# A change to a kernel

A Trainium2 kernel in raw Bass. Each change is traced through the code before it is run; then its result is given, and at the end why.

## The inputs

From the reference program:

~~~python
kernel_name = 'mk_flamingo_gated_d1_seqx_r8_1c1614'
~~~

The reference program's inputs, by name, type and shape:

~~~text
x: float32 [64, 128, 128]
ctx_512: float32 [64, 77, 64]
g_xattn: float32 [1]
g_ffn: float32 [1]
L0_xattn_Wq: float32 [128, 128]
L0_xattn_bq: float32 [128]
L0_xattn_Wk: float32 [64, 128]
L0_xattn_bk: float32 [128]
L0_xattn_Wv: float32 [64, 128]
L0_xattn_bv: float32 [128]
L0_xattn_Wo: float32 [128, 128]
L0_xattn_bo: float32 [128]
L0_ffn_Wg: float32 [128, 8]
L0_ffn_bg: float32 [8]
L0_ffn_W1: float32 [8, 128, 512]
L0_ffn_b1: float32 [8, 512]
L0_ffn_W2: float32 [8, 512, 128]
L0_ffn_b2: float32 [8, 128]
~~~

## The kernel

This version passes the check below. Parts that the changes do not touch are left out, as marked.

~~~python
from contextlib import ExitStack
import concourse.bass as bass
from concourse import mybir
F32 = mybir.dt.float32
F32R = mybir.dt.float32r
F16 = mybir.dt.float16
BF16 = mybir.dt.bfloat16
I32 = mybir.dt.int32
ALU = mybir.AluOpType
ACT = mybir.ActivationFunctionType
AX = mybir.AxisListType
HEADS = 16
DK = 8
EPS = 1e-5
GH = 4
TERMS = 3
ROWS = TERMS * GH * DK
VW = 27
def at(eng, sem, value):
    if not isinstance(value, int) or value > 0:
        eng.wait_ge(sem, value)
def flamingo(nc, x, ctx_in, g_xattn, g_ffn, Wq, bq, Wk, bk, Wv, bv, Wo, bo, Wg, bg, W1, b1, W2, b2, out, STAGE=9):
    B, T, D = x.shape
    KV, DC = ctx_in.shape[1:]
    NG = HEADS // GH
    CB = 4
    LOADS = 8
    XB = B // LOADS
    GW = GH * KV
    HALF = HEADS // 2
    SCALE = float(1.0 / (DK ** 0.5))
    E, _, F = W1.shape
    FC = F // 128
    TILE = 256
    SUB = TILE // 128
    TILES = 2 * B * T // TILE + E
    O_B1 = F
    O_W2 = F + FC
    O_B2 = O_W2 + FC * D
    BUNDLE = O_B2 + D
    es = ExitStack()
    with es:
        routed = nc.dram_tensor("routed", (TILES * TILE, D), F32, kind="Internal").ap()
        expert_out = nc.dram_tensor("expert_out", (TILES * TILE, D), F32, kind="Internal").ap()
        def sb(name, shape, dt=F32):
            return es.enter_context(nc.sbuf_tensor(name, shape, dt))
        def ps(name, shape, dt=F32):
            return es.enter_context(nc.psum_tensor(name, shape, dt))
        def sem(name):
            return es.enter_context(nc.semaphore(name))
        ident = sb("ident", [128, 128])
# ... lines 52 to 60 left out
        xs = sb("xs", [T, B, D])
        mean = sb("mean", [T, B, 2])
        rstd = sb("rstd", [T, B])
        shift = sb("shift", [T, B])
        half_power = sb("half_power", [T, B])
        early_ctx = sb("early_ctx", [128, B * KV])
# ... lines 67 to 75 left out
        xn = sb("xn", [T, 2, D])
# ... lines 77 to 82 left out
        early_p = sb("early_p", [128, 2 * HEADS * T])
# ... lines 84 to 94 left out
        before = sb("before", [T, T], BF16)
# ... lines 96 to 101 left out
        weight = sb("weight", [T, B, 2])
# ... lines 103 to 105 left out
        slots = sb("slots", [T, B, 2], I32)
        ntile = sb("ntile", [T, E])
        ntile_i = sb("ntile_i", [T, E], I32)
        cum = sb("cum", [T, 2, E])
        first_row = sb("first_row", [T, E])
        tile_no = sb("tile_no", [1, TILES])
        reached = sb("reached", [1, TILES, E - 1])
        tile_f = sb("tile_f", [1, TILES])
        tile_expert = sb("tile_expert", [1, TILES], I32)
        zeros = sb("zeros", [128, SUB * D])
        slot_now = sb("slot_now", [T, 2, 2], I32)
        def part(space, start, *dims):
            size = 1
            for d in dims:
                size *= d
            view = space[:, start:start + size]
            if len(dims) == 2:
                return view.rearrange("p (a b) -> p a b", b=dims[1])
            return view.rearrange("p (a b c) -> p a b c", b=dims[1], c=dims[2])
        wbuf = part(early_ctx, 0, 2, BUNDLE)
        hT = part(early_ctx, 2 * BUNDLE, 2, FC, TILE)
        xg = part(early_p, 0, 2, SUB, D)
        xgT = part(early_p, 2 * TILE, 2, TILE)
        yb = part(early_p, 4 * TILE, 2, SUB, D)
        picked = part(early_p, 6 * TILE, 2, 2, D)
        result = part(early_p, 8 * TILE, 2, D)
        s_ps = ps("s_ps", [T, 2, 512])
        st_ps = ps("st_ps", [128, 2, 2, 512])
        av_ps = ps("av_ps", [T, 512])
        misc_ps = ps("misc_ps", [128, 512])
        const_made = sem("const_made")
        weights_in = sem("weights_in")
# ... lines 138 to 173 left out
        x2_done = sem("x2_done")
        xbo_done = sem("xbo_done")
        stored = sem("stored")
        chain = sem("chain")
        pool_passed = sem("pool_passed")
        dve_passed = sem("dve_passed")
        zeros_made = sem("zeros_made")
        wg_in = sem("wg_in")
        experts_in = sem("experts_in")
        stat2 = sem("stat2")
        rstd2 = sem("rstd2")
        xn2_done = sem("xn2_done")
        xn2T_ps = sem("xn2T_ps")
# ... lines 187 to 193 left out
        row_done = sem("row_done")
        scattered = [sem(f"scattered{u}") for u in range(2)]
        cleared = sem("cleared")
# ... lines 197 to 200 left out
        xgT_sb = sem("xgT_sb")
        h_ps = sem("h_ps")
        h_sb = sem("h_sb")
        y_ps = sem("y_ps")
        y_done = sem("y_done")
        y_out = [sem(f"y_out{u}") for u in range(2)]
        slot_done = sem("slot_done")
        gathered = [sem(f"gathered{u}") for u in range(2)]
        res_chain = sem("res_chain")
        res_done = sem("res_done")
        res_out = [sem(f"res_out{u}") for u in range(2)]
        block = es.enter_context(nc.Block())
        STATS_DONE = B // 4 * 9
        KEYS_CLEAR = 6 + 2 * TERMS
        ALL_CONSTS = 13 + 2 * TERMS + 3
        LAST = 6
        def steps(eng, step):
            for k in range(LAST):
                step(k, k % 2)
            with eng.Fori(0, (B - LAST) // 2) as i:
                for u in range(2):
                    step(i * 2 + (LAST + u), u)
            for k in range(B, B + LAST):
                step(k, k % 2)
        def tile_steps(eng, step):
            for k in range(4):
                step(k, k % 2)
            with eng.Fori(0, (TILES - 4) // 2) as i:
                for u in range(2):
                    step(i * 2 + (4 + u), u)
            for k in range(TILES, TILES + 2):
                step(k, k % 2)
        def has_tile(k, lag):
            return not isinstance(k, int) or 0 <= k - lag < TILES
        def has(k, lag):
            return not isinstance(k, int) or 0 <= k - lag < B
        @block.sync
        def _(sp):
            def load_ctx(c, u):
                if isinstance(c, int):
                    at(sp, const_made, 3)
                else:
                    sp.wait_ge(ctxT_ps, c - 1)
                src = ctx_in[c * CB:(c + 1) * CB] if isinstance(c, int) else ctx_in[bass.ds(c * CB, CB)]
                sp.dma_start(ctx_rows[:, u, :, 0:DC], src.rearrange("b p d -> p b d")).then_inc(ctx_in_u[u], 16)
# ... lines 246 to 255 left out
            for u in range(2):
                load_ctx(u, u)
            sp.wait_ge(const_made, KEYS_CLEAR)
            for t in range(TERMS):
                sp.dma_start(wk3[DC:DC + 1, :, 32 * t:32 * t + 32],
                             bk.rearrange("(a g i) -> a g i", a=1, g=NG)).then_inc(weights_in, 16)
            for n in range(LOADS):
                sp.dma_start(xs[:, n * XB:(n + 1) * XB, :],
                             x[n * XB:(n + 1) * XB].rearrange("b p d -> p b d")).then_inc(x_in[n], 16)
            with sp.Fori(0, B // CB // 2 - 1) as i:
                for u in range(2):
                    load_ctx(i * 2 + (u + 2), u)
            sp.wait_ge(zeros_made, 1)
            sp.dma_start(routed.rearrange("(i p s) d -> p i (s d)", p=128, s=SUB),
                         zeros[:, :].unsqueeze(1).broadcast_to([128, TILES, SUB * D])).then_inc(cleared, 16)
            if STAGE == 1:
                sp.wait_ge(x2_done, B)
                sp.dma_start(out.rearrange("b p d -> p b d"), xs[:, :, :]).then_inc(stored, 16)
                sp.wait_ge(stored, 16)
            sp.wait_ge(av_done, 2 * B)
            view = experts
# ... lines 277 to 280 left out
            for c in range(FC):
                sp.dma_start(view[:, :, O_W2 + c * D:O_W2 + (c + 1) * D],
                             W2[:, c * 128:(c + 1) * 128, :].rearrange("e p d -> p e d")).then_inc(experts_in, 16)
            sp.dma_start(view[:, :, O_B2:BUNDLE], b2.partition_broadcast(128)).then_inc(experts_in, 16)
            for u in range(2):
                sp.wait_ge(scattered[u], 16 * B)
            def load_tile(i, u):
                if not isinstance(i, int):
                    sp.wait_ge(xgT_ps, i - 1)
                sp.dma_start(xg[:, u], routed[bass.ds(i * TILE, TILE), :].rearrange("(p s) d -> p s d", s=SUB)).then_inc(xg_in[u], 16)
            for u in range(2):
                load_tile(u, u)
            with sp.Fori(0, TILES // 2 - 1) as i:
                for u in range(2):
                    load_tile(i * 2 + (u + 2), u)
            with sp.Fori(0, B // 2) as i:
                for u in range(2):
                    b = i * 2 + u
                    sp.wait_ge(res_done, b + 1)
                    sp.dma_start(out[bass.ds(b, 1)].rearrange("a p d -> p (a d)"), result[:, u, :]).then_inc(res_out[u], 16)
            for u in range(2):
                sp.wait_ge(res_out[u], 16 * (B // 2))
        WEIGHT_LOADS = 16 * (4 * TERMS + 2)
        @block.gpsimd
        def _(pool):
            made = [0]
            def make(instruction):
                made[0] += 1
                instruction.then_inc(const_made, 1)
                pool.wait_ge(const_made, made[0])
            make(nc.gpsimd.memset(ident[:, :], 0.0))
            make(nc.gpsimd.affine_select(out=ident[:, :], in_=ident[:, :], compare_op=ALU.not_equal, fill=1.0,
# ... lines 313 to 327 left out
            make(nc.gpsimd.affine_select(out=before[:, :], in_=ones[:, :], compare_op=ALU.is_gt, fill=0.0,
                                         base=0, pattern=[[1, T]], channel_multiplier=-1))
            make(nc.gpsimd.iota(rank_e[:, :], pattern=[[-1, E]], base=E, channel_multiplier=0,
                                allow_small_or_imprecise_dtypes=True))
            make(nc.gpsimd.iota(tile_no[:, :], pattern=[[1, TILES]], base=0, channel_multiplier=0,
                                allow_small_or_imprecise_dtypes=True))
            nc.gpsimd.memset(zeros[:, :], 0.0).then_inc(zeros_made, 1)
            vv = vparts.rearrange("p b (h c) -> p (b h) c", c=VW)
            make(nc.gpsimd.memset(vv[:, :, DK:DK + 1], 1.0))
            make(nc.gpsimd.memset(vv[:, :, 2 * DK + 1:2 * DK + 2], 0.0))
            make(nc.gpsimd.memset(vv[:, :, 3 * DK + 2:3 * DK + 3], 0.0))
            pool.wait_ge(mean_done, B // 4 * 9 + 1)
            nc.gpsimd.tensor_tensor(rstd[:, :], rstd[:, :], half_power[:, :], ALU.pow).then_inc(rstd_done, 1)
            def step(k, u):
                if has(k, 1):
                    b = k - 1
                    pool.wait_ge(xn_done, k)
                    pool.wait_ge(km_done, k)
                    if isinstance(k, int) and k == 1:
                        pool.wait_ge(bo_scaled, 1)
                    nc.gpsimd.tensor_tensor(xs[:, b, :], xs[:, b, :], bo_rows[:, :], ALU.add).then_inc(xbo_done, 1)
                    v = 1 - u
                    pool.wait_ge(qh_done, k)
                    pool.wait_ge(xbo_done, k)
                    rows = qst[32:64, v]
                    nc.gpsimd.tensor_tensor(rows, qb[32:64, :, :], rows.bitcast(F32), ALU.subtract).then_inc(q_done, 1)
                if has(k, 0):
                    pool.wait_ge(k_done, k + 1)
                    at(pool, q_done, k)
                    at(pool, st_done, 2 * k - 2)
                    nc.gpsimd.tensor_tensor(
                        km[0:ROWS, u], kst[:, u].bitcast(F32).unsqueeze(2).broadcast_to([ROWS, NG, GH, KV]),
                        headmask[:, :].unsqueeze(1).unsqueeze(3).broadcast_to([ROWS, NG, GH, KV]),
                        ALU.mult).then_inc(km_done, 1)
            steps(pool, step)
            pool.wait_ge(stat2, B // 4 * 9 + 1)
            nc.gpsimd.tensor_tensor(rstd[:, :], rstd[:, :], half_power[:, :], ALU.pow).then_inc(rstd2, 1)
            pool.wait_ge(cleared, 16)
            with pool.Fori(0, B // 2) as i:
                for u in range(2):
                    b = i * 2 + u
                    pool.wait_ge(row_done, b * 2 + 2)
                    nc.gpsimd.sem_inc(pool_passed)
                    for c in range(2):
                        nc.gpsimd.indirect_dma_start(
                            out=routed, out_offset=bass.IndirectOffsetOnAxis(ap=slot_now[:, u, c:c + 1], axis=0),
                            in_=xn[:, u, :], in_offset=None).then_inc(scattered[u], 16)
            def store_y(i, u):
                pool.wait_ge(y_done, i + 1)
                pool.dma_start(expert_out[bass.ds(i * TILE, TILE), :].rearrange("(p s) d -> p s d", s=SUB),
                               yb[:, u]).then_inc(y_out[u], 16)
            with pool.Fori(0, TILES // 2) as i:
                for u in range(2):
                    store_y(i * 2 + u, u)
            for u in range(2):
                pool.wait_ge(y_out[u], 16 * (TILES // 2))
            with pool.Fori(0, B // 2) as i:
                for u in range(2):
                    b = i * 2 + u
                    pool.wait_ge(slot_done, b + 1)
                    nc.gpsimd.sem_inc(pool_passed)
                    for c in range(2):
                        nc.gpsimd.indirect_dma_start(
                            out=picked[:, u, c, :], out_offset=None, in_=expert_out,
                            in_offset=bass.IndirectOffsetOnAxis(ap=slot_now[:, u, c:c + 1], axis=0)).then_inc(gathered[u], 16)
        @block.scalar
        def _(act):
            act.dma_start(wg[:, :], Wg).then_inc(wg_in, 16)
            act.dma_start(bg_rows[:, :], bg.partition_broadcast(T)).then_inc(wg_in, 16)
            act.dma_start(wo[:, :], Wo).then_inc(gates_done, 16)
            act.dma_start(bo_rows[:, :], bo.partition_broadcast(T)).then_inc(gates_done, 16)
# ... lines 399 to 404 left out
            nc.scalar.activation(bo_rows[:, :], bo_rows[:, :], ACT.Copy, scale=gate[:, 0:1]).then_inc(bo_scaled, 1)
            act.wait_ge(const_made, 2)
            nc.scalar.activation(neg_ident[:, :], ident[:, :], ACT.Copy, scale=-1.0).then_inc(wo_scaled, 1)
            with act.Fori(0, B // CB // 2) as i:
                for u in range(2):
# ... lines 410 to 412 left out
                    nc.scalar.activation(ctxT_now[:, u, :], src, ACT.Copy).then_inc(ctxT_sb, 1)
                    nc.scalar.activation(ctxT[0:DC + 1, bass.ds(c * (CB * KV), CB * KV)], src, ACT.Copy).then_inc(ctxT_sb, 1)
                    act.wait_ge(v_ps, c + 1)
                    nc.scalar.activation(
# ... lines 417 to 419 left out
            def step(k, u):
                def exp(half, dst, done):
                    nc.scalar.activation(dst[:, u, half * HALF:(half + 1) * HALF, :],
                                         st_ps[0:KV, half, :, :].rearrange("p a (h q) -> p (a h) q", q=T),
                                         ACT.Exp, scale=SCALE).then_inc(done, 1)
                if has(k, 5):
                    v = 1 - u
                    act.wait_ge(ccT_ps, k - 4)
                    at(act, proj_done, k - 5)
                    nc.scalar.activation(ccT[:, v, :], misc_ps[:, 0:T], ACT.Copy).then_inc(ccT_sb, 1)
                if has(k, 0):
                    at(act, xnT_ps, k - 1)
                    one = (lambda t: t[:, k:k + 1] if isinstance(k, int) else t[:, bass.ds(k, 1)])
                    nc.scalar.activation(xn[:, u, :], xs[:, k, :], ACT.Identity, bias=one(shift),
                                         scale=one(rstd)).then_inc(xn_done, 1)
                if has(k, 2):
                    act.wait_ge(st_done, 2 * k - 3)
# ... lines 437 to 446 left out
                if has(k, 0):
                    act.wait_ge(xnT_ps, k + 1)
                    at(act, q_ps, k - 1)
                    nc.scalar.activation(xnT[:, u, :], misc_ps[:, 0:T], ACT.Copy).then_inc(xnT_sb, 1)
                if has(k, 2):
                    act.wait_ge(st_done, 2 * k - 2)
# ... lines 453 to 460 left out
            with act.Fori(0, B // 2) as i:
                for u in range(2):
                    b = i * 2 + u
                    act.wait_ge(xn2T_ps, b + 1)
                    nc.scalar.activation(xnT[:, u, :], misc_ps[:, 0:T], ACT.Copy).then_inc(xn2T_sb, 1)
            act.wait_ge(logits_done, 1)
            nc.scalar.activation(probs[:, :, :], logits[:, :, :], ACT.Exp).then_inc(gate_exp, 1)
            def hidden(i, u):
                act.wait_ge(h_ps, i + 1)
                act.wait_ge(w1_done, i + 1)
                if not isinstance(i, int):
                    act.wait_ge(y_ps, i - 1)
                for c in range(FC):
                    nc.scalar.activation(hT[:, u, c, :], st_ps[:, u, c // 2, (c % 2) * TILE:(c % 2 + 1) * TILE],
                                         ACT.Gelu_apprx_tanh, bias=wbuf[:, u, O_B1 + c:O_B1 + c + 1]).then_inc(h_sb, 1)
            for u in range(2):
                hidden(u, u)
            with act.Fori(0, TILES // 2 - 1) as i:
                for u in range(2):
                    hidden(i * 2 + (u + 2), u)
        @block.vector
        def _(dve):
            def statistics(first, count, done):
                with dve.Fori(0, count // 4) as i:
                    for j in range(4):
                        nc.vector.bn_stats(stats[:, j, :], xs[:, i * 4 + (first + j), :]).then_inc(done, 1)
                    for j in range(4):
                        dve.wait_ge(done, i * 9 + (first // 4 * 9 + j + 1))
                        nc.vector.sem_inc(dve_passed)
                        nc.vector.bn_aggr(moments[:, j, :], stats[:, j, :]).then_inc(done, 1)
                    dve.wait_ge(done, i * 9 + (first // 4 * 9 + 8))
                    nc.vector.tensor_copy(mean[:, bass.ds(i * 4 + first, 4), :], moments[:, :, :]).then_inc(done, 1)
                    dve.wait_ge(done, i * 9 + (first // 4 * 9 + 9))
            for n in range(LOADS):
                dve.wait_ge(x_in[n], 16)
                statistics(n * XB, XB, mean_done)
            nc.vector.tensor_scalar(rstd[:, :], mean[:, :, 1], EPS, None, ALU.add).then_inc(mean_done, 1)
            with dve.Fori(0, B // CB // 2) as i:
                for u in range(2):
# ... lines 500 to 503 left out
                    dve.wait_ge(v1_done, c + 1)
                    nc.vector.tensor_tensor(rest, v, parts[:, :, 0:DK], ALU.subtract).then_inc(v_chain, 1)
                    dve.wait_ge(v_chain, c * 3 + 1)
                    nc.vector.tensor_copy(parts[:, :, DK + 1:2 * DK + 1], rest).then_inc(v_chain, 1)
                    dve.wait_ge(v_chain, c * 3 + 2)
                    nc.vector.tensor_tensor(parts[:, :, 2 * DK + 2:3 * DK + 2], rest, parts[:, :, DK + 1:2 * DK + 1],
                                            ALU.subtract).then_inc(v_chain, 1)
            dve.wait_ge(rstd_done, 1)
            nc.vector.scalar_tensor_tensor(out=shift[:, :], in0=mean[:, :, 0], scalar=-1.0, in1=rstd[:, :],
                                           op0=ALU.mult, op1=ALU.mult).then_inc(mean_done, 1)
            dve.wait_ge(weights_in, WEIGHT_LOADS)
            def step(k, u):
                def maxima(g):
                    dve.wait_ge(s_done, 4 * k - 3 + g)
                    if g == 0:
                        at(dve, st_done, 2 * k - 4)
                    nc.vector.tensor_reduce(
                        mx[:, 1 - u, g * GH:(g + 1) * GH],
                        s_ps[:, g % 2, 0:GW].rearrange("p (h k) -> p h k", h=GH), AX.X, ALU.max).then_inc(max_done, 1)
                def low_part(g):
                    v = 1 - u
                    if g % 2 == 0:
                        dve.wait_ge(exp_done, 2 * k - 5 + g // 2)
                        dve.wait_ge(p1_done, 2 * k - 5 + g // 2)
                        at(dve, av_done, 2 * k - 9 + g // 2)
                    hs = slice(g * GH, (g + 1) * GH)
                    nc.vector.tensor_tensor(p2[:, v, hs, :], p32[:, v, hs, :], p1[:, v, hs, :],
                                            ALU.subtract).then_inc(p2_done, 1)
                if has(k, 3):
                    low_part(0)
                if has(k, 5):
                    b = k - 5
                    dve.wait_ge(proj_done, k - 4)
                    dve.wait_ge(xbo_done, k - 4)
                    nc.vector.tensor_tensor(xs[:, b, :], misc_ps[:, 0:D], xs[:, b, :], ALU.add).then_inc(x2_done, 1)
                if has(k, 3):
                    low_part(1)
# ... lines 541 to 578 left out
            def link(instruction):
                made[0] += 1
                instruction.then_inc(chain, 1)
                dve.wait_ge(chain, made[0])
# ... lines 583 to 586 left out
            def norm2(b, u, done):
                nc.vector.tensor_scalar(xn[:, u, :], xs[:, b, :], mean[:, b, 0:1], rstd[:, bass.ds(b, 1)],
                                        ALU.subtract, ALU.mult).then_inc(done, 1)
# ... lines 590 to 621 left out
            nc.vector.tensor_tensor(chosen[:, :, :], onehot[:, :, 0, :], onehot[:, :, 1, :],
                                    ALU.add).then_inc(chosen_done, 1)
            link(nc.vector.tensor_tensor(row_stat[:, :], top[:, :, 0], top[:, :, 1], ALU.add))
            link(nc.vector.tensor_scalar(row_stat[:, :], row_stat[:, :], 1e-8, None, ALU.add))
# ... lines 626 to 670 left out
                                         cum[0:1, c, 0:E - 1].unsqueeze(1).broadcast_to([1, TILES, E - 1]), ALU.is_ge))
            link(nc.vector.tensor_reduce(tile_f[:, :], reached[:, :, :], AX.X, ALU.add))
            nc.vector.tensor_copy(tile_expert[:, :], tile_f[:, :]).then_inc(table_done, 1)
            def dispatch(b, u):
                if not isinstance(b, int):
                    dve.wait_ge(scattered[u], (b - u) * 16)
                norm2(b, u, row_done)
                nc.vector.tensor_copy(slot_now[:, u, :], slots[:, b, :]).then_inc(row_done, 1)
            for u in range(2):
                dispatch(u, u)
            with dve.Fori(0, B // 2 - 1) as i:
                for u in range(2):
                    dispatch(i * 2 + (u + 2), u)
            dve.wait_ge(table_done, 1)
            dve.wait_ge(experts_in, 16 * (2 + 2 * FC))
            def tile_step(k, u):
                if has_tile(k, 0):
                    dve.wait_ge(xgT_ps, k + 1)
                    if has_tile(k, 2):
                        dve.wait_ge(h_ps, k - 1)
                    nc.vector.tensor_copy(xgT[:, u, :], misc_ps[:, 0:TILE]).then_inc(xgT_sb, 1)
                    idx = tile_expert[0:1, k:k + 1] if isinstance(k, int) else tile_expert[0:1, bass.ds(k, 1)]
                    e = dve.value_load(idx, min_val=0, max_val=E - 1)
                    if has_tile(k, 2):
                        dve.wait_ge(h_sb, (k - 1) * FC)
                    nc.vector.tensor_copy(wbuf[:, u, 0:O_W2], arena[:, bass.ds(e * BUNDLE, O_W2)]).then_inc(w1_done, 1)
                if has_tile(k, 2):
                    dve.wait_ge(y_ps, k - 1)
                    if has_tile(k, 4):
                        dve.wait_ge(y_out[u], (k - u) * 8 - 16)
                    nc.vector.tensor_tensor(yb[:, u], s_ps[:, u, 0:TILE].rearrange("p (s d) -> p s d", s=SUB),
                                            wbuf[:, u, O_B2:BUNDLE].unsqueeze(1).broadcast_to([128, SUB, D]), ALU.add).then_inc(y_done, 1)
                if has_tile(k, 0):
                    if has_tile(k, 2):
                        dve.wait_ge(y_done, k - 1)
                    nc.vector.tensor_copy(wbuf[:, u, O_W2:BUNDLE],
                                          arena[:, bass.ds(e * BUNDLE + O_W2, BUNDLE - O_W2)]).then_inc(w2_done, 1)
            tile_steps(dve, tile_step)
            def place_of(b, u):
                nc.vector.tensor_copy(slot_now[:, u, :], slots[:, b, :]).then_inc(slot_done, 1)
            def finish(b, u, later):
                dve.wait_ge(gathered[u], (b - u) * 16 + 32)
                if later:
                    dve.wait_ge(res_out[u], (b - u) * 8)
                nc.vector.scalar_tensor_tensor(out=result[:, u, :], in0=picked[:, u, 0, :],
                                               scalar=weight[:, b, 0:1], in1=xs[:, b, :],
                                               op0=ALU.mult, op1=ALU.add).then_inc(res_chain, 1)
                dve.wait_ge(res_chain, b + 1)
                nc.vector.scalar_tensor_tensor(out=result[:, u, :], in0=picked[:, u, 1, :],
                                               scalar=weight[:, b, 1:2], in1=result[:, u, :],
                                               op0=ALU.mult, op1=ALU.add).then_inc(res_done, 1)
            for u in range(2):
                dve.wait_ge(scattered[u], 16 * B)
            for u in range(2):
                place_of(u, u)
            for u in range(2):
                finish(u, u, False)
                place_of(u + 2, u)
            with dve.Fori(0, B // 2 - 2) as i:
                for u in range(2):
                    b = i * 2 + (u + 2)
                    finish(b, u, True)
                    place_of(b + 2, u)
            for u in range(2):
                finish(B - 2 + u, u, True)
        @block.tensor
        def _(pe):
            pe.wait_ge(const_made, ALL_CONSTS)
            pe.wait_ge(weights_in, WEIGHT_LOADS)
            pe.wait_ge(wo_scaled, 2)
            def values(c, u):
                first = isinstance(c, int)
                pe.wait_ge(ctx_in_u[u], 16 if first else (c - u) * 8 + 16)
                dst = misc_ps if u == 0 else av_ps
                for j in range(CB):
                    last = nc.tensor.transpose(dst[0:DC + 1, j * KV:(j + 1) * KV], ctx_rows[:, u, j, :],
                                               ident[0:KV, 0:KV])
                last.then_inc(ctxT_ps, 1)
                pe.wait_ge(ctxT_sb, c * 2 + 2)
                if not first:
                    pe.wait_ge(v_chain, c * 3 - 5)
                for j in range(CB):
                    last = nc.tensor.matmul(st_ps[0:KV, u, 0, j * D:(j + 1) * D],
                                            ctxT_now[:, u, j * KV:(j + 1) * KV], wv[:, :], start=True, stop=True)
                last.then_inc(v_ps, 1)
            for u in range(2):
                values(u, u)
# ... lines 758 to 760 left out
            def step(k, u):
                def scores_t(half):
                    if half == 0:
                        pe.wait_ge(max_done, 4 * k - 4)
                    at(pe, p1_done, 2 * k - 5 + half)
                    for n in range(HALF):
                        h = half * HALF + n
                        dst = st_ps[0:KV, half, n // GH, (n % GH) * T:(n % GH + 1) * T]
                        nc.tensor.matmul(dst, km[:, u, h // GH, h % GH, :], qst[:, u, h // GH, :],
                                         start=True, stop=False)
                        last = nc.tensor.matmul(dst, mx[:, u, h:h + 1].broadcast_to([T, KV]), neg_ident[:, :],
                                                start=False, stop=True)
                    last.then_inc(st_done, 1)
                def scores(g):
                    v = 1 - u
                    if g == 0:
                        pe.wait_ge(q_done, k)
                        pe.wait_ge(km_done, k)
                    at(pe, max_done, 4 * k - 5 + g)
                    nc.tensor.matmul(s_ps[:, g % 2, 0:GW], qst[:, v, g, :],
                                     km[:, v, g].rearrange("p h k -> p (h k)"),
                                     start=True, stop=True).then_inc(s_done, 1)
                def weighted(half):
                    b = k - 4
                    if half == 0:
                        pe.wait_ge(p2_done, 4 * k - 12)
                        at(pe, osum_done, k - 4)
                    for h in range(half * HALF, (half + 1) * HALF):
                        nc.tensor.matmul(av_ps[:, h * VW:(h + 1) * VW], p1[:, u, h, :],
                                         vparts[:, b, h * VW:(h + 1) * VW], start=True, stop=False)
                        last = nc.tensor.matmul(av_ps[:, h * VW + DK + 1:(h + 1) * VW], p2[:, u, h, :],
                                                vparts[:, b, h * VW:h * VW + 2 * DK + 2], start=False, stop=True)
                    last.then_inc(av_done, 1)
# ... lines 794 to 803 left out
                if has(k, 5):
                    pe.wait_ge(ccT_sb, k - 4)
                    nc.tensor.matmul(misc_ps[:, 0:D], ccT[:, 1 - u, :], wo[:, :], start=True, stop=True).then_inc(proj_done, 1)
                if has(k, 2):
                    scores_t(0)
                if has(k, 0):
# ... lines 810 to 813 left out
                    for g in range(NG):
                        last = nc.tensor.matmul(misc_ps[0:ROWS, g * KV:(g + 1) * KV], wk3[:, g, :],
                                                ctxT[:, bass.ds(k * KV, KV)], start=True, stop=True)
                    last.then_inc(k_ps, 1)
                if has(k, 4):
                    weighted(1)
                if has(k, 2):
                    scores_t(1)
                if has(k, 0):
                    pe.wait_ge(xn_done, k + 1)
                    pe.wait_ge(k_done, k + 1)
                    nc.tensor.transpose(misc_ps[:, 0:T], xn[:, u, :], ident[:, :]).then_inc(xnT_ps, 1)
                if has(k, 1):
                    scores(0)
                    scores(1)
                if has(k, 0):
                    pe.wait_ge(xnT_sb, k + 1)
                    for g in range(NG):
                        last = nc.tensor.matmul(misc_ps[0:ROWS, g * T:(g + 1) * T], wq3[:, g, :], xnT[:, u, :],
                                                start=True, stop=True)
                    last.then_inc(q_ps, 1)
                if has(k, 1):
                    scores(2)
# ... lines 837 to 843 left out
            with pe.Fori(0, B // 2) as i:
                for u in range(2):
                    b = i * 2 + u
                    pe.wait_ge(xn2_done, b + 1)
                    pe.wait_ge(xn2T_sb, b)
                    nc.tensor.transpose(misc_ps[:, 0:T], xn[:, u, :], ident[:, :]).then_inc(xn2T_ps, 1)
                    pe.wait_ge(xn2T_sb, b + 1)
                    nc.tensor.matmul(av_ps[:, bass.ds(b * E, E)], xnT[:, u, :], wg[:, :],
                                     start=True, stop=True).then_inc(gate_done, 1)
            pe.wait_ge(chosen_done, 1)
            pe.wait_ge(max_done, 4 * B)
            rows = chosen[:, :, :].rearrange("p b e -> p (b e)")
            nc.tensor.matmul(s_ps[:, 0, :], ones[:, :], rows, start=True, stop=True).then_inc(count_done, 1)
            nc.tensor.matmul(s_ps[:, 1, :], before[:, :], rows, start=True, stop=True).then_inc(count_done, 1)
            def tile_step(k, u):
                if has_tile(k, 0):
                    pe.wait_ge(xg_in[u], (k // 2) * 16 + 16 if isinstance(k, int) else (k - u) * 8 + 16)
                    at(pe, xgT_sb, k)
                    for s_ in range(SUB):
                        last = nc.tensor.transpose(misc_ps[:, s_ * 128:(s_ + 1) * 128], xg[:, u, s_, :], ident[:, :])
                    last.then_inc(xgT_ps, 1)
                if has_tile(k, 1):
                    v = 1 - u
                    pe.wait_ge(xgT_sb, k)
                    pe.wait_ge(w1_done, k)
                    if has_tile(k, 3):
                        pe.wait_ge(h_sb, (k - 2) * FC)
                    for c in range(FC):
                        last = nc.tensor.matmul(st_ps[:, v, c // 2, (c % 2) * TILE:(c % 2 + 1) * TILE],
                                                wbuf[:, v, c * 128:(c + 1) * 128], xgT[:, v, :], start=True, stop=True)
                    last.then_inc(h_ps, 1)
                if has_tile(k, 2):
                    pe.wait_ge(h_sb, (k - 1) * FC)
                    pe.wait_ge(w2_done, k - 1)
                    if has_tile(k, 4):
                        pe.wait_ge(y_done, k - 3)
                    for s_ in range(SUB):
                        for c in range(FC):
                            last = nc.tensor.matmul(s_ps[:, u, s_ * D:(s_ + 1) * D],
                                                    hT[:, u, c, s_ * 128:(s_ + 1) * 128],
                                                    wbuf[:, u, O_W2 + c * D:O_W2 + (c + 1) * D],
                                                    start=(c == 0), stop=(c == FC - 1))
                    last.then_inc(y_ps, 1)
            pe.wait_ge(table_done, 1)
            tile_steps(pe, tile_step)
_INS = ['x', 'ctx_512', 'g_xattn', 'g_ffn', 'L0_xattn_Wq', 'L0_xattn_bq', 'L0_xattn_Wk', 'L0_xattn_bk', 'L0_xattn_Wv',
        'L0_xattn_bv', 'L0_xattn_Wo', 'L0_xattn_bo', 'L0_ffn_Wg', 'L0_ffn_bg', 'L0_ffn_W1', 'L0_ffn_b1', 'L0_ffn_W2',
        'L0_ffn_b2']
def kernel(**inputs):
# ... lines 893 to 898 left out
    for name in _INS:
        a = _np.ascontiguousarray(inputs[name])
        arrays[f"in_{name}"] = a
        args.append(nc.dram_tensor(f"in_{name}", a.shape, _mybir.dt.from_np(a.dtype), kind="ExternalInput").ap())
    shape = inputs["x"].shape
    args.append(nc.dram_tensor("out_x", shape, _mybir.dt.float32, kind="ExternalOutput").ap())
# ... lines 905 to 907 left out
~~~

## The check

Each version is built for the chip and then run in the instruction-level simulator with its race detector on. The run must end, and the outputs must be finite and agree with the reference within bounds. A version can fail by a data race, a semaphore race, a deadlock, NaN or inf, wrong values, a read of memory that it has not written, or a refusal by the build. The simulator fills memory that was never written with NaN and refuses most reads of bytes that still belong to an earlier tile.

## Change 1, to the kernel above

~~~diff
--- before.py
+++ after.py
@@ -34,14 +34,15 @@
     TILE = 256
     SUB = TILE // 128
     TILES = 2 * B * T // TILE + E
+    RB = 4
     O_B1 = F
     O_W2 = F + FC
     O_B2 = O_W2 + FC * D
     BUNDLE = O_B2 + D
     es = ExitStack()
     with es:
-        routed = nc.dram_tensor("routed", (TILES * TILE, D), F32, kind="Internal").ap()
-        expert_out = nc.dram_tensor("expert_out", (TILES * TILE, D), F32, kind="Internal").ap()
+        routed = nc.dram_tensor("routed", (TILES * TILE, D + 1), F32, kind="Internal").ap()
+        expert_out = nc.dram_tensor("expert_out", (2 * B * T + TILE, D), F32, kind="Internal").ap()
         def sb(name, shape, dt=F32):
             return es.enter_context(nc.sbuf_tensor(name, shape, dt))
         def ps(name, shape, dt=F32):
@@ -112,7 +113,10 @@
         reached = sb("reached", [1, TILES, E - 1])
         tile_f = sb("tile_f", [1, TILES])
         tile_expert = sb("tile_expert", [1, TILES], I32)
-        zeros = sb("zeros", [128, SUB * D])
+        padding = sb("padding", [128, SUB, D + 1])
+        result_row = sb("result_row", [T, B, 2], I32)
+        row_first = sb("row_first", [128, 2, SUB], I32)
+        row_now = sb("row_now", [128, 2, SUB], I32)
         slot_now = sb("slot_now", [T, 2, 2], I32)
         def part(space, start, *dims):
             size = 1
@@ -124,11 +128,11 @@
             return view.rearrange("p (a b c) -> p a b c", b=dims[1], c=dims[2])
         wbuf = part(early_ctx, 0, 2, BUNDLE)
         hT = part(early_ctx, 2 * BUNDLE, 2, FC, TILE)
-        xg = part(early_p, 0, 2, SUB, D)
-        xgT = part(early_p, 2 * TILE, 2, TILE)
-        yb = part(early_p, 4 * TILE, 2, SUB, D)
-        picked = part(early_p, 6 * TILE, 2, 2, D)
-        result = part(early_p, 8 * TILE, 2, D)
+        nrow = part(early_ctx, 2 * BUNDLE + 2 * FC * TILE, 2, 2, D + 1)
+        xgT = part(early_p, 0, 2, TILE)
+        yb = part(early_p, 2 * TILE, 2, SUB, D)
+        picked = part(early_p, 4 * TILE, 2, RB, 2 * D)
+        xg = part(early_p, 4 * TILE + 4 * RB * D, 2, SUB, D + 1)
         s_ps = ps("s_ps", [T, 2, 512])
         st_ps = ps("st_ps", [128, 2, 2, 512])
         av_ps = ps("av_ps", [T, 512])
@@ -177,7 +181,6 @@
         chain = sem("chain")
         pool_passed = sem("pool_passed")
         dve_passed = sem("dve_passed")
-        zeros_made = sem("zeros_made")
         wg_in = sem("wg_in")
         experts_in = sem("experts_in")
         stat2 = sem("stat2")
@@ -204,15 +207,16 @@
         y_ps = sem("y_ps")
         y_done = sem("y_done")
         y_out = [sem(f"y_out{u}") for u in range(2)]
-        slot_done = sem("slot_done")
-        gathered = [sem(f"gathered{u}") for u in range(2)]
+        row_first_done = sem("row_first_done")
+        row_now_done = sem("row_now_done")
+        picked_in = [sem(f"picked_in{u}") for u in range(2)]
         res_chain = sem("res_chain")
         res_done = sem("res_done")
-        res_out = [sem(f"res_out{u}") for u in range(2)]
+        res_out = sem("res_out")
         block = es.enter_context(nc.Block())
         STATS_DONE = B // 4 * 9
         KEYS_CLEAR = 6 + 2 * TERMS
-        ALL_CONSTS = 13 + 2 * TERMS + 3
+        ALL_CONSTS = 16 + 2 * TERMS + 3
         LAST = 6
         def steps(eng, step):
             for k in range(LAST):
@@ -265,9 +269,10 @@
             with sp.Fori(0, B // CB // 2 - 1) as i:
                 for u in range(2):
                     load_ctx(i * 2 + (u + 2), u)
-            sp.wait_ge(zeros_made, 1)
+            sp.wait_ge(const_made, ALL_CONSTS)
             sp.dma_start(routed.rearrange("(i p s) d -> p i (s d)", p=128, s=SUB),
-                         zeros[:, :].unsqueeze(1).broadcast_to([128, TILES, SUB * D])).then_inc(cleared, 16)
+                         padding[:, :, :].rearrange("p s d -> p (s d)").unsqueeze(1).broadcast_to(
+                             [128, TILES, SUB * (D + 1)])).then_inc(cleared, 16)
             if STAGE == 1:
                 sp.wait_ge(x2_done, B)
                 sp.dma_start(out.rearrange("b p d -> p b d"), xs[:, :, :]).then_inc(stored, 16)
@@ -287,19 +292,25 @@
             def load_tile(i, u):
                 if not isinstance(i, int):
                     sp.wait_ge(xgT_ps, i - 1)
+                    sp.wait_ge(row_first_done, i - 1)
                 sp.dma_start(xg[:, u], routed[bass.ds(i * TILE, TILE), :].rearrange("(p s) d -> p s d", s=SUB)).then_inc(xg_in[u], 16)
             for u in range(2):
                 load_tile(u, u)
             with sp.Fori(0, TILES // 2 - 1) as i:
                 for u in range(2):
                     load_tile(i * 2 + (u + 2), u)
-            with sp.Fori(0, B // 2) as i:
-                for u in range(2):
-                    b = i * 2 + u
-                    sp.wait_ge(res_done, b + 1)
-                    sp.dma_start(out[bass.ds(b, 1)].rearrange("a p d -> p (a d)"), result[:, u, :]).then_inc(res_out[u], 16)
             for u in range(2):
-                sp.wait_ge(res_out[u], 16 * (B // 2))
+                sp.wait_ge(y_out[u], 16 * SUB * (TILES // 2))
+            def load_picked(c, u):
+                if not isinstance(c, int):
+                    sp.wait_ge(res_done, (c - 1) * RB)
+                sp.dma_start(picked[:, u], expert_out[bass.ds(c * (RB * T * 2), RB * T * 2), :].rearrange(
+                    "(b t c) d -> t b (c d)", b=RB, c=2)).then_inc(picked_in[u], 16)
+            for u in range(2):
+                load_picked(u, u)
+            with sp.Fori(0, B // RB // 2 - 1) as i:
+                for u in range(2):
+                    load_picked(i * 2 + (u + 2), u)
         WEIGHT_LOADS = 16 * (4 * TERMS + 2)
         @block.gpsimd
         def _(pool):
@@ -331,7 +342,10 @@
                                 allow_small_or_imprecise_dtypes=True))
             make(nc.gpsimd.iota(tile_no[:, :], pattern=[[1, TILES]], base=0, channel_multiplier=0,
                                 allow_small_or_imprecise_dtypes=True))
-            nc.gpsimd.memset(zeros[:, :], 0.0).then_inc(zeros_made, 1)
+            make(nc.gpsimd.iota(result_row[:, :, :], pattern=[[2 * T, B], [1, 2]], base=0, channel_multiplier=2))
+            make(nc.gpsimd.memset(padding[:, :, 0:D], 0.0))
+            make(nc.gpsimd.iota(padding[:, :, D].bitcast(I32), pattern=[[1, SUB]], base=2 * B * T,
+                                channel_multiplier=SUB))
             vv = vparts.rearrange("p b (h c) -> p (b h) c", c=VW)
             make(nc.gpsimd.memset(vv[:, :, DK:DK + 1], 1.0))
             make(nc.gpsimd.memset(vv[:, :, 2 * DK + 1:2 * DK + 2], 0.0))
@@ -366,30 +380,22 @@
             with pool.Fori(0, B // 2) as i:
                 for u in range(2):
                     b = i * 2 + u
-                    pool.wait_ge(row_done, b * 2 + 2)
+                    pool.wait_ge(row_done, b * 3 + 3)
                     nc.gpsimd.sem_inc(pool_passed)
                     for c in range(2):
                         nc.gpsimd.indirect_dma_start(
                             out=routed, out_offset=bass.IndirectOffsetOnAxis(ap=slot_now[:, u, c:c + 1], axis=0),
-                            in_=xn[:, u, :], in_offset=None).then_inc(scattered[u], 16)
-            def store_y(i, u):
-                pool.wait_ge(y_done, i + 1)
-                pool.dma_start(expert_out[bass.ds(i * TILE, TILE), :].rearrange("(p s) d -> p s d", s=SUB),
-                               yb[:, u]).then_inc(y_out[u], 16)
+                            in_=nrow[:, u, c, :], in_offset=None).then_inc(scattered[u], 16)
             with pool.Fori(0, TILES // 2) as i:
                 for u in range(2):
-                    store_y(i * 2 + u, u)
-            for u in range(2):
-                pool.wait_ge(y_out[u], 16 * (TILES // 2))
-            with pool.Fori(0, B // 2) as i:
-                for u in range(2):
-                    b = i * 2 + u
-                    pool.wait_ge(slot_done, b + 1)
+                    k = i * 2 + u
+                    pool.wait_ge(row_now_done, k + 1)
+                    pool.wait_ge(y_done, k + 1)
                     nc.gpsimd.sem_inc(pool_passed)
-                    for c in range(2):
+                    for s_ in range(SUB):
                         nc.gpsimd.indirect_dma_start(
-                            out=picked[:, u, c, :], out_offset=None, in_=expert_out,
-                            in_offset=bass.IndirectOffsetOnAxis(ap=slot_now[:, u, c:c + 1], axis=0)).then_inc(gathered[u], 16)
+                            out=expert_out, out_offset=bass.IndirectOffsetOnAxis(ap=row_now[:, u, s_:s_ + 1], axis=0),
+                            in_=yb[:, u, s_, :], in_offset=None).then_inc(y_out[u], 16)
         @block.scalar
         def _(act):
             act.dma_start(wg[:, :], Wg).then_inc(wg_in, 16)
@@ -478,6 +484,11 @@
             with act.Fori(0, TILES // 2 - 1) as i:
                 for u in range(2):
                     hidden(i * 2 + (u + 2), u)
+            with act.Fori(0, B // RB) as i:
+                act.wait_ge(res_done, i * RB + RB)
+                act.dma_start(out[bass.ds(i * RB, RB)].rearrange("b p d -> p b d"),
+                              xs[:, bass.ds(i * RB, RB), :]).then_inc(res_out, 16)
+            act.wait_ge(res_out, 16 * (B // RB))
         @block.vector
         def _(dve):
             def statistics(first, count, done):
@@ -674,7 +685,10 @@
             def dispatch(b, u):
                 if not isinstance(b, int):
                     dve.wait_ge(scattered[u], (b - u) * 16)
-                norm2(b, u, row_done)
+                nc.vector.tensor_scalar(nrow[:, u, :, 0:D], xs[:, b, :].unsqueeze(1).broadcast_to([T, 2, D]),
+                                        mean[:, b, 0:1], rstd[:, bass.ds(b, 1)],
+                                        ALU.subtract, ALU.mult).then_inc(row_done, 1)
+                nc.vector.tensor_copy(nrow[:, u, :, D].bitcast(I32), result_row[:, b, :]).then_inc(row_done, 1)
                 nc.vector.tensor_copy(slot_now[:, u, :], slots[:, b, :]).then_inc(row_done, 1)
             for u in range(2):
                 dispatch(u, u)
@@ -684,8 +698,16 @@
             dve.wait_ge(table_done, 1)
             dve.wait_ge(experts_in, 16 * (2 + 2 * FC))
             def tile_step(k, u):
+                if has_tile(k, 2):
+                    if has_tile(k, 4):
+                        dve.wait_ge(y_out[u], (k - u) * 8 * SUB - 16 * SUB)
+                    dve.wait_ge(row_first_done, k - 1)
+                    nc.vector.tensor_copy(row_now[:, u, :], row_first[:, u, :]).then_inc(row_now_done, 1)
                 if has_tile(k, 0):
                     dve.wait_ge(xgT_ps, k + 1)
+                    if has_tile(k, 2):
+                        dve.wait_ge(row_now_done, k - 1)
+                    nc.vector.tensor_copy(row_first[:, u, :], xg[:, u, :, D].bitcast(I32)).then_inc(row_first_done, 1)
                     if has_tile(k, 2):
                         dve.wait_ge(h_ps, k - 1)
                     nc.vector.tensor_copy(xgT[:, u, :], misc_ps[:, 0:TILE]).then_inc(xgT_sb, 1)
@@ -696,8 +718,6 @@
                     nc.vector.tensor_copy(wbuf[:, u, 0:O_W2], arena[:, bass.ds(e * BUNDLE, O_W2)]).then_inc(w1_done, 1)
                 if has_tile(k, 2):
                     dve.wait_ge(y_ps, k - 1)
-                    if has_tile(k, 4):
-                        dve.wait_ge(y_out[u], (k - u) * 8 - 16)
                     nc.vector.tensor_tensor(yb[:, u], s_ps[:, u, 0:TILE].rearrange("p (s d) -> p s d", s=SUB),
                                             wbuf[:, u, O_B2:BUNDLE].unsqueeze(1).broadcast_to([128, SUB, D]), ALU.add).then_inc(y_done, 1)
                 if has_tile(k, 0):
@@ -706,33 +726,19 @@
                     nc.vector.tensor_copy(wbuf[:, u, O_W2:BUNDLE],
                                           arena[:, bass.ds(e * BUNDLE + O_W2, BUNDLE - O_W2)]).then_inc(w2_done, 1)
             tile_steps(dve, tile_step)
-            def place_of(b, u):
-                nc.vector.tensor_copy(slot_now[:, u, :], slots[:, b, :]).then_inc(slot_done, 1)
-            def finish(b, u, later):
-                dve.wait_ge(gathered[u], (b - u) * 16 + 32)
-                if later:
-                    dve.wait_ge(res_out[u], (b - u) * 8)
-                nc.vector.scalar_tensor_tensor(out=result[:, u, :], in0=picked[:, u, 0, :],
-                                               scalar=weight[:, b, 0:1], in1=xs[:, b, :],
-                                               op0=ALU.mult, op1=ALU.add).then_inc(res_chain, 1)
-                dve.wait_ge(res_chain, b + 1)
-                nc.vector.scalar_tensor_tensor(out=result[:, u, :], in0=picked[:, u, 1, :],
-                                               scalar=weight[:, b, 1:2], in1=result[:, u, :],
-                                               op0=ALU.mult, op1=ALU.add).then_inc(res_done, 1)
-            for u in range(2):
-                dve.wait_ge(scattered[u], 16 * B)
-            for u in range(2):
-                place_of(u, u)
-            for u in range(2):
-                finish(u, u, False)
-                place_of(u + 2, u)
-            with dve.Fori(0, B // 2 - 2) as i:
-                for u in range(2):
-                    b = i * 2 + (u + 2)
-                    finish(b, u, True)
-                    place_of(b + 2, u)
-            for u in range(2):
-                finish(B - 2 + u, u, True)
+            with dve.Fori(0, B // RB // 2) as i:
+                for u in range(2):
+                    c = i * 2 + u
+                    dve.wait_ge(picked_in[u], i * 16 + 16)
+                    for w in range(2):
+                        done = res_chain if w == 0 else res_done
+                        for j in range(RB):
+                            b = c * RB + j
+                            if w == 1:
+                                dve.wait_ge(res_chain, b + 1)
+                            nc.vector.scalar_tensor_tensor(
+                                out=xs[:, b, :], in0=picked[:, u, j, w * D:(w + 1) * D], scalar=weight[:, b, w:w + 1],
+                                in1=xs[:, b, :], op0=ALU.mult, op1=ALU.add).then_inc(done, 1)
         @block.tensor
         def _(pe):
             pe.wait_ge(const_made, ALL_CONSTS)
@@ -860,7 +866,7 @@
                     pe.wait_ge(xg_in[u], (k // 2) * 16 + 16 if isinstance(k, int) else (k - u) * 8 + 16)
                     at(pe, xgT_sb, k)
                     for s_ in range(SUB):
-                        last = nc.tensor.transpose(misc_ps[:, s_ * 128:(s_ + 1) * 128], xg[:, u, s_, :], ident[:, :])
+                        last = nc.tensor.transpose(misc_ps[:, s_ * 128:(s_ + 1) * 128], xg[:, u, s_, 0:D], ident[:, :])
                     last.then_inc(xgT_ps, 1)
                 if has_tile(k, 1):
                     v = 1 - u
~~~

### Trace

1. Hunks, in diff order.
- Header: `RB = 4`; `routed` rows grow to D+1; `expert_out` becomes 2BT+TILE rows.
- SBUF: `zeros` becomes `padding`; `result_row`, `row_first`, `row_now` are new.
- Views: `nrow` in `early_ctx`; `xgT`, `yb`, `picked`, `xg` re-placed in `early_p`; `result` gone.
- Semaphores: `zeros_made`, `slot_done`, `gathered` out; `row_first_done`, `row_now_done`, `picked_in` in; `res_out` single; `ALL_CONSTS` 13 to 16.
- sync: padding fill, `load_tile` wait, `load_picked`.
- gpsimd: three constants, scatter of `nrow`, scatter of `yb`.
- scalar: stores `xs` to `out`.
- vector: `dispatch`, `tile_step`, final loop.
- tensor: transpose reads `xg[..., 0:D]`.

2. Sizes. HEADS*DK = 128 = D, T = 128, SUB = 2. `early_p` is 2*16*128 = 4096 columns. `xgT` takes 0..512, `yb` 512..1024, `picked` 2*4*256 = 2048 columns from 1024 to 3072, and `xg` 2*2*129 = 516 from 3072 to 3588. These are disjoint and inside. `nrow` follows `hT` with 516 more columns of `early_ctx`, whose width is B*KV; that end stays unchecked.

3. Constants. Three `make` calls are added (one iota, one memset, one iota) after the older ones, and the old zeros memset was not counted, so 16+2*TERMS+3 is the new total. They come after `KEYS_CLEAR`, whose prefix is unchanged. SP waits `ALL_CONSTS` before the fill from `padding`; the printed `make` calls wait only on their own `const_made`, so no cycle appears there. `padding` columns 0:D are memset and column D gets the iota, so every byte is written.

4. Row numbers. `result_row` is 2T*b + c + 2p, which is (b*T+t)*2+c. The reader's `"(b t c) d -> t b (c d)"` with c=2 matches: slot w of token (b,t) sits at `w*D:(w+1)*D`. The row numbers remain below 2^24 for these shapes (s_ps of 512 columns holds B*E, so B is at most 512 and 2BT+255 at most 131327). The Trainium skill says VectorE converts integers through fp32, exact only below 2^24, so the int32 copies are exact. DMAs and same-size bitcasts keep bits; TensorE reads only 0:D, so the integer pattern never enters a matmul.

5. Dispatch. Each b now gives three `row_done` increments; the pool waits `b * 3 + 3`, so b=0 needs 3, b=1 needs 6. Reuse: b=2, u=0 waits `scattered[0]` 32, both scatters of b=0. b=3 waits `(3-1)*16` = 32 on the other semaphore. The last b follows the same formula. Does `nrow` collide with live context? Dispatch follows the routing results on VectorE, which follow PE's gate matmuls, which follow the key matmuls reading the context on PE; `wbuf` and `hT` lie below `nrow`. It closes on that chain, apart from omitted lines.

6. Tile loop, VectorE. k=0: waits `xgT_ps` 1, so PE has already passed `xg_in`, then copies `row_first[0]`. k=2: waits `row_first_done` 1, copies `row_now[0]`, waits `row_now_done` 1, then refills `row_first[0]`. k=4: waits `y_out[0]` 4*16-32 = 32, exactly the two scatters of tile 0. k=5 on u=1 gives 32 likewise. k=TILES (u=0) waits TILES*16-32, which counts tiles through TILES-4. The old `y_out` wait before `yb` was moved up, not lost. `load_tile(2)` waits both `xgT_ps` 1 and `row_first_done` 1, covering both readers of `xg[:,0]`.

7. Could it lock? The wait at k=4 needs tile 0's scatter, which needs `row_now_done` 1 and `y_done` 1, both produced at k=2. Tile 0's `y_ps` needs `w2_done` 1, given at k=0. No cycle. SP ends on `16 * SUB * (TILES // 2)` per u, the full count.

8. Scatter addresses. Indices within one DMA must be unique. Real rows are unique; padding rows are 2BT + 2p + s, unique across p. The largest is 2BT+255, inside `expert_out`. All 2BT real rows are written before `load_picked`.

9. Do two tiles write one padding row? Yes: wholly empty tiles at the end, and partial tiles of different experts, reuse the same 256 rows. Tile k and tile k+1 have only `y_done`/`row_now_done` between them; nothing waits for tile k's completion before tile k+1 is issued, and the skill says that two DMAs on one queue are not ordered. So the writes can overlap in DRAM. The values are never read: `load_picked` stops at row 2BT. Whether the detector flags it depends on how it resolves indirect destinations. The earlier scatters into whole `routed` are likewise unordered between b and b+1, though to disjoint rows; a detector taking the whole tensor with no queue order would have refused those. Only one that resolves actual rows and grants no queue order refuses the new ones. This stays the open risk.

10. Final loop. c=0 waits `picked_in[0]` 16. With w=0 four instructions update `xs[b]`, each raising `res_chain`; with w=1 each waits `b + 1`, so its read-after-write is covered by a semaphore. `load_picked(2)` waits `res_done` 4, chunk 0 finished; c=3 waits 8. The last chunk pair waits `picked_in` B/RB/2*16, matching its loads. ACT waits `i * RB + RB` before reading `xs`, and each chunk of `xs` is not touched later. Only the full total of `res_out` is waited for, so shared increments are harmless.

11. Operands. The broadcast `xs` input has step 0 on a free dimension, which is an ordinary element step; scalars are `[P,1]` fp32. DMA row width is 129 on both `nrow` and `routed`. The fill maps `p i (s d)` with 258 on both sides. SBUF operands all start at partition 0, so no quadrant mismatch arises.

12. Forecast. Values, counts and reuse close. The riskiest new access is the `yb` scatter: its buffer reuse is closed by `dve.wait_ge(y_out[u], (k - u) * 8 * SUB - 16 * SUB)`, while its shared dump rows are unordered yet unread. A pass is somewhat more likely than a report; a data race on `expert_out` is the alternative.

Verdict before the run: it passes the check (chance of passing: 60 in 100).

### Result

The version failed with a data race.

~~~text
RaceCondition: Single-core race (core 0)
WRITE(expert_out) without proper synchronization with prior op WRITE(expert_out) that updates y_out1 to 1072, but this WRITE only waited on y_out1 >= 1056. Both are SDMA packets (numbered per (queue, engine) ring, over the whole run, in the order their producers registered them): prior is packet #262 on SWDGE queue 0 (qPoolDynamic) engine 8; current is packet #264 on SWDGE queue 0 (qPoolDynamic) engine 8: same ring (engine 8), but no packet from #262 up to (not including) #264 carries DMB or WB, and a bit on the later packet itself orders nothing before it. Remedy: DMB or WB on the earlier pac [cut]
Prior Instruction I-433 :  PL DMACopy out=[dt.float32@expert_out_set:[[128, 16640], [1, 128]]] in=[dt.float32@early_p_set+768:[[4096, 128], [1, 128]], dt.int32@row_now_set+2:[[4, 128], [1, 1]], R[Pool_last_index_431]] queue=qPoolDynamic mode=Copy oob_is_err=True cce_op=AluOpType.bypass single_packet=False ant_dge_precooked=False  update:S[y_out1]+=16
Current Instruction I-422 :  PL DMACopy out=[dt.float32@expert_out_set:[[128, 16640], [1, 128]]] in=[dt.float32@early_p_set+512:[[4096, 128], [1, 128]], dt.int32@row_now_set:[[4, 128], [1, 1]], R[Pool_last_index_420]] queue=qPoolDynamic mode=Copy oob_is_err=True cce_op=AluOpType.bypass single_packet=False ant_dge_precooked=False  update:S[y_out0]+=16
~~~

## Trying a fix

Step 9 found it: `y_out1` 1072 is the 67th increment, the `s_` 0 scatter of tile 67; tile 68's only waited for tile 65 (1056). The packets share engine 8 of one ring. The cut message leaves this unchanged. The pool must await each previous tile's full `y_out` count.

~~~diff
--- before.py
+++ after.py
@@ -392,4 +392,5 @@
                     pool.wait_ge(row_now_done, k + 1)
                     pool.wait_ge(y_done, k + 1)
+                    pool.wait_ge(y_out[1 - u], i * (16 * SUB) + u * (16 * SUB))
                     nc.gpsimd.sem_inc(pool_passed)
                     for s_ in range(SUB):
~~~

Tile 68 now waits `y_out[1]` for 34 * 32 = 1088, both scatters of tile 67; an odd tile waits `y_out[0]` for 32 * (i + 1). The next increments of the awaited semaphore are issued after the wait. The two scatters within one tile keep disjoint rows. Tile k-1 never needs tile k, so no lock arises. A zero wait at i = 0 has a precedent in `xn2T_sb`. The remaining risk is a second fault in the final loop or the views. Chance of passing: 84 in 100.

The patched version passed the check.

The pass confirms step 9's fault and that every count is reached; the patched version was not run on a chip. The wait cures the race but over-orders: tiles without common padding rows lose their overlap too. "The pool must await" is too strong: separate rows per tile would also do. "Tile k-1 never needs tile k" holds only for tile k's scatter: its `y_done` follows VectorE's copies for tile k.

## Why change 1 failed

The deciding rule, in the message and on the Trainium skill's DMA page: one ring does not order a DMA write after an earlier DMA write. The old `store_y` needed no such order, because `bass.ds(i * TILE, TILE)` gave each tile its own rows.

On a chip the rows are never read: `load_picked` stops at row 2BT = 16384. By the code only the checker objects (not run).

The trace in hindsight. Step 9 found the fault: "nothing waits for tile k's completion before tile k+1 is issued". It then left open "how it resolves indirect destinations", and step 12 forecast a pass on values never read. The `routed` scatters had already narrowed that doubt. The passing kernel issues those of b=0 and b=1 with no completion wait between them, so its checker either resolves the rows or grants queue order. Step 9 itself cited the skill page denying queue order; that page describes the chip, but a checker that keeps its rule has to resolve rows here, and then it refuses equal ones, so a report was the likelier outcome. Whether anything reads the rows is no defence: the race is between two writes.

Step 9 does not say that the rows can race only between neighbours. Before tile k is scattered, the `y_out` wait on VectorE has covered tile k-2, so one wait for tile k-1 was enough in the patched version. Step 3 is loose: the new constants precede the three `vv` memsets, though the total holds.

To carry over. When a scatter sends padding to shared dump rows, check that successive DMAs cannot name the same row without a completion wait between them, even if nobody reads it; being on one queue does not order a write after an earlier write.
